# A change to a kernel

A Trainium2 kernel in raw Bass. Each change is traced through the code before it is run; then its result is given, and at the end why.

## The inputs

From the reference program:

~~~python
kernel_name = 'mk_macaron_d2_jaxref_r8_e0b0c8'
~~~

The reference program's inputs, by name, type and shape:

~~~text
L0_attn_x: float32 [4, 512, 128]
L0_attn_wq: float32 [128, 128]
L0_attn_wk: float32 [128, 128]
L0_attn_wv: float32 [128, 128]
L0_attn_out_w: float32 [128, 128]
L0_attn_out_b: float32 [128]
L0_ffn_q_node_w: float32 [15, 128]
L0_ffn_q_node_b: float32 [15]
L0_ffn_q_w1: float32 [16, 128, 64]
L0_ffn_q_b1: float32 [16, 64]
L0_ffn_q_w2: float32 [16, 64, 128]
L0_ffn_q_b2: float32 [16, 128]
L0_ffn_k_node_w: float32 [15, 128]
L0_ffn_k_node_b: float32 [15]
L0_ffn_k_w1: float32 [16, 128, 64]
L0_ffn_k_b1: float32 [16, 64]
L0_ffn_k_w2: float32 [16, 64, 128]
L0_ffn_k_b2: float32 [16, 128]
L0_ffn_v_node_w: float32 [15, 128]
L0_ffn_v_node_b: float32 [15]
L0_ffn_v_w1: float32 [16, 128, 64]
L0_ffn_v_b1: float32 [16, 64]
L0_ffn_v_w2: float32 [16, 64, 128]
L0_ffn_v_b2: float32 [16, 128]
L1_attn_norm_w: float32 [128]
L1_attn_W_in: float32 [128, 512]
L1_attn_conv_w: float32 [256, 4]
L1_attn_conv_b: float32 [256]
L1_attn_W_x: float32 [256, 96]
L1_attn_W_dt: float32 [64, 256]
L1_attn_b_dt: float32 [256]
L1_attn_A_log: float32 [256, 16]
L1_attn_D: float32 [256]
L1_attn_W_out: float32 [256, 128]
L1_ffn_gate_w: float32 [8, 128]
L1_ffn_gate_bias: float32 [8]
L1_ffn_w1: float32 [8, 256, 128]
L1_ffn_w2: float32 [8, 128, 256]
L1_ffn_w3: float32 [8, 256, 128]
L1_ffn_sw1: float32 [256, 128]
L1_ffn_sw2: float32 [128, 256]
L1_ffn_sw3: float32 [256, 128]
~~~

## The kernel

This version passes the check below. Parts that the changes do not touch are left out, as marked.

~~~python
from contextlib import ExitStack
import numpy as np
import concourse.bass as bass
from concourse import mybir
F32 = mybir.dt.float32
F32R = mybir.dt.float32r
BF16 = mybir.dt.bfloat16
ALU = mybir.AluOpType
ACT = mybir.ActivationFunctionType
AX_X = mybir.AxisListType.X
P = 128
T = 512
NT = T // P
# ... lines 14 to 18 left out
EXPERTS, MLPS = 8, 9
MSTEPS = MLPS * 2
HEADS, DH, SLOTS = 16, 8, 6
NSTATE, NHALF = 16, 2
EPS = 1e-5
LEAF_SCALE = float(np.float32(1.0) / np.sqrt(P).astype(np.float32))
HEAD_SCALE = float(1.0 / np.sqrt(np.float32(DH)))
LAYERS = ["ffn", "mha", "ffn", "moe", "mamba", "moe"]
# ... lines 27 to 36 stand in the diff
    def __init__(self, sem, kind, per, step=1):
        self.sem, self.kind, self.per, self.step = sem, kind, per, step
        self.made = 0
    def by(self, instruction):
        self.made += 1
        instruction.then_inc(self.sem, self.step)
    def at(self, k, i):
        assert 0 <= i < self.per and 0 <= k < COUNT[self.kind]
        return (k * self.per + i + 1) * self.step
    def whole(self):
        assert self.made == self.per * COUNT[self.kind], (self.made, self.per, self.kind)
def program(nc, A, out):
    with ExitStack() as ctx:
        def sb(name, shape, dt=F32, stack=ctx):
            return stack.enter_context(nc.sbuf_tensor(name, shape, dt))
        def sem(name):
            return ctx.enter_context(nc.semaphore(name))
        bank = ctx.enter_context(nc.psum_tensor("bank", [P, 8, T], F32))
# ... lines 55 to 57 left out
        aw = [sb(f"aw_{s}", [P, 5, P], F32R) for s in "hl"]
        win = [sb(f"win_{s}", [P, 4, P], F32R) for s in "hl"]
        rw = [sb(f"rw_{s}", [P, 96 + EXPERTS], F32R) for s in "hl"]
# ... lines 61 to 79 stand in the diff
        pick = sb("pick", [96, 32], BF16)
        X = sb("X", [P, 2, NT, P])
# ... lines 82 to 89 left out
        st = sb("st", [P, NT, 6])
        mv = sb("mv", [P, NT, 2])
        small = sb("small", [P, 8, NT])
        lnv, y0, ve, y2, rstd, gmax, gsum, grec = (small[:, i, :] for i in range(8))
        gbuf = sb("gbuf", [P, 8, NT, EXPERTS])
        glog, gexp, gsc, gbi, grank, gcmb, gr1, gr2 = (gbuf[:, i] for i in range(8))
        cparts = sb("cparts", [P, NT, 96], BF16)
# ... lines 97 to 124 left out
        s = ExitStack()
        a_q = sb("a_q", [P, HEADS // 2, T], BF16, s)
# ... lines 127 to 144 stand in the diff
        n_sz = sb("n_sz", [P, NHALF, T], F32, s)
        n_dtr = sb("n_dtr", [64, T], F32, s)
# ... lines 147 to 155 left out
        s.close()
# ... lines 157 to 164 stand in the diff
            return signals[-1]
        loaded = sem("loaded")
        split_done = sem("split_done")
        setup_done = sem("setup_done")
        pair_done = sem("pair_done")
        dve_set = sem("dve_set")
        unit_done = sem("unit_done")
# ... lines 172 to 178 stand in the diff
        r_rsq = sig("r_rsq", "mamba", 1)
# ... lines 180 to 188 left out
        e_sub = sig("e_sub", "moe", 1)
        e_exp = sig("e_exp", "moe", 1)
# ... lines 191 to 213 left out
        m_hi = sig("m_hi", "moe", MSTEPS)
        m_lo = sig("m_lo", "moe", MSTEPS)
# ... lines 216 to 249 stand in the diff
        n_cvs = sig("n_cvs", "mamba", 2)
# ... lines 251 to 276 left out
        kth = [sum(1 for v in UNITS[:u] if v[0] == UNITS[u][0]) for u in range(len(UNITS))]
        NU = len(UNITS)
        def unit_end(eng, j, u):
            eng.drain().then_inc(unit_done, 1)
            if u < NU - 1:
                eng.wait_ge(unit_done, 4 * (u + 1))
            else:
# ... lines 284 to 290 stand in the diff
        def _(sp):
# ... lines 292 to 298 stand in the diff
            sp.dma_start(biasw[0:32, :], A["leaf_mask"]).then_inc(loaded, 16)
            sp.wait_ge(split_done, 7)
            sp.wait_ge(dve_set, 6)
            sp.dma_start(stage_b[:], A["bias"]).then_inc(loaded, 16)
            with sp.Fori(0, PAIRS) as j:
                for p in range(2):
                    sp.dma_start(X[:, p], A["x"][bass.ds(j * 2 + p, 1)].rearrange("o t p d -> p (o t) d")) \
                        .then_inc(x_in, 16)
                for u, (kind, p) in enumerate(UNITS):
# ... lines 308 to 337 stand in the diff
                sp.wait_ge(x_out, 32)
                sp.sem_clear(range(numbers[0], numbers[-1] + 1))
                sp.sem_inc(pair_done, 1)
# ... lines 341 to 356 stand in the diff
                            pool.wait_ge(a_fill.sem, a_fill.at(k, 1 - odd))
# ... lines 358 to 368 stand in the diff
                        n_a1.by(nc.gpsimd.tensor_scalar(n_low[:], n_u[:], -0.5, 1.0, ALU.mult, ALU.add))
                        pool.wait_ge(n_a1.sem, n_a1.at(k, 0))
                        n_lows.by(nc.gpsimd.tensor_tensor(n_low[:], n_low[:], n_u[:], ALU.mult))
                        for n in range(2 * NSTATE):
# ... lines 373 to 375 left out
                            if n >= 2:
# ... lines 377 to 382 stand in the diff
            act.wait_ge(loaded, 16 * NLOAD)
            for dst, src in ((fw1, stage_w[0]), (fw2, stage_w[1]), (aw, stage_w[2]), (win, stage_w[3]),
                             (rw, stage_w[4]), (mw, stage_w[5])):
                nc.scalar.activation(dst[0][:], src[:], ACT.Copy).then_inc(split_done, 1)
            nc.scalar.activation(amat[:], amat[:], ACT.Exp).then_inc(split_done, 1)
# ... lines 388 to 390 left out
            nc.scalar.activation(amat[:], amat[:], ACT.Copy).then_inc(setup_done, 1)
            act.wait_ge(setup_done, 3)
            def prologue(j, u, stage):
                if u == NU:
# ... lines 395 to 421 stand in the diff
                        act.wait_ge(f_s1.sem, f_s1.at(k, i))
# ... lines 423 to 442 left out
            def probs(j, k, qt):
                act.wait_ge(f_max.sem, f_max.at(k, qt))
                if qt >= 2:
                    act.wait_ge(f_ptr.sem, f_ptr.at(k, qt - 2))
                f_prob.by(act.activation(f_p[:, qt % 2, :], bank[:, 5, :], ACT.Exp, bias=f_s[:, 1, qt:qt + 1],
                                         scale=LEAF_SCALE, accum_out=f_s[:, 2, qt:qt + 1]))
            def copy_pT(j, k, qt):
                act.wait_ge(f_ptr.sem, f_ptr.at(k, qt))
                f_pok.by(act.activation(f_pT[:, :, qt * P:(qt + 1) * P],
                                        bank[:, 6, :].rearrange("p (t q) -> p t q", t=NT), ACT.Copy))
            def moe(j, u, k):
                for i in range(MSTEPS + 1):
# ... lines 455 to 464 left out
                    if i in ACT_STAGES:
                        prologue(j, u + 1, ACT_STAGES[i])
                act.wait_ge(m_s2.sem, m_s2.at(k, MSTEPS - 1))
# ... lines 468 to 485 stand in the diff
                    act.wait_ge(a_s2.sem, a_s2.at(k, s_))
                    if s_ >= 4:
                        act.wait_ge(a_pv.sem, a_pv.at(k, (s_ - 4) // 2))
# ... lines 489 to 503 stand in the diff
                    n_xps.by(act.activation(n_xp[:, m, 3:3 + T], bank[:, m, :], ACT.Copy))
# ... lines 505 to 522 left out
                for n in range(NSTATE):
# ... lines 524 to 531 left out
                    if n in ACT_STAGES:
                        prologue(j, u + 1, ACT_STAGES[n])
                act.wait_ge(n_o.sem, n_o.at(k, 0))
# ... lines 535 to 541 stand in the diff
                    {"ffn": ffn, "moe": moe, "mha": mha, "mamba": mamba}[kind](j, u, kth[u])
                    unit_end(act, j, u)
        @block.vector
        def _(dve):
            V = nc.vector
            dve.wait_ge(loaded, 16 * NLOAD)
            for n, (dst, src) in enumerate(((fw1, stage_w[0]), (fw2, stage_w[1]), (aw, stage_w[2]), (win, stage_w[3]),
                                            (rw, stage_w[4]), (mw, stage_w[5]))):
                dve.wait_ge(split_done, n + 1)
                V.tensor_tensor(dst[1][:], src[:], dst[0][:].bitcast(F32), ALU.subtract).then_inc(dve_set, 1)
            dve.wait_ge(loaded, 16 * (NLOAD + 1))
            count = [6]
            def set_step(ins):
                count[0] += 1
                ins.then_inc(dve_set, 1)
# ... lines 557 to 563 left out
            V.memset(ve, 1.0).then_inc(setup_done, 1)
            dve.wait_ge(setup_done, 3)
            steps = [0]
            def step(j, ins):
                steps[0] += 1
                ins.then_inc(dve_step, 1)
                dve.wait_ge(dve_step, steps[0])
# ... lines 571 to 578 left out
            def prologue(j, u, stage):
                if u == NU:
                    return
                kind, p = UNITS[u]
                k = kth[u]
                if stage == "stats":
                    if u < 2:
# ... lines 586 to 598 stand in the diff
                        ins = V.tensor_scalar(xn[:, p, t, :], X[:, p, t, :], mv[:, t, 0:1], rstd[:, t:t + 1],
                                              ALU.subtract, ALU.mult)
# ... lines 601 to 611 left out
                if stage == "rms" and kind == "mamba":
                    dve.wait_ge(r_rsq.sem, r_rsq.at(k, 0))
                    dve.wait_ge(r_var.sem, r_var.at(k, 0))
                    newton(j)
                    for t in range(NT):
                        ins = V.tensor_scalar(xm[p][:, t, :], xn[:, p, t, :], rstd[:, t:t + 1], None, ALU.mult)
# ... lines 618 to 622 left out
                    g_xl.by(V.scalar_tensor_tensor(xT[1][:, p, :], bank[:, 7, :], norm_w if kind == "mamba" else 1.0,
                                                   xT[0][:, p, :].bitcast(F32), ALU.mult, ALU.subtract))
# ... lines 625 to 665 left out
            def add_rows(j, p, src, scale=1.0):
                V.scalar_tensor_tensor(flat(X[:, p]), src, scale, flat(X[:, p]), ALU.mult, ALU.add)
# ... lines 668 to 692 left out
            def score_max(j, k, qt):
                dve.wait_ge(f_sco.sem, f_sco.at(k, qt))
                step(j, V.tensor_reduce(f_s[:, 0, qt:qt + 1], bank[:, 5, :], AX_X, ALU.max))
                f_max.by(V.tensor_scalar(f_s[:, 1, qt:qt + 1], f_s[:, 0, qt:qt + 1], -LEAF_SCALE, None, ALU.mult))
            def moe(j, u, k, p):
                for i in range(MSTEPS):
# ... lines 699 to 710 left out
                    if i in DVE_STAGES:
                        prologue(j, u + 1, DVE_STAGES[i])
# ... lines 713 to 753 stand in the diff
                for m in range(2):
# ... lines 755 to 757 left out
                    for c in range(1, 4):
                        ins = V.scalar_tensor_tensor(n_cv[:, m, :], n_xp[:, m, c:c + T], conv_w[:, m, c:c + 1],
# ... lines 760 to 769 left out
                for m in range(2):
                    dve.wait_ge(n_abss.sem, n_abss.at(k, m))
                    ins = V.tensor_scalar(n_pos[:, m, :], bank[:, m, :], b_dt[:, m:m + 1], 0.0, ALU.add, ALU.max)
# ... lines 773 to 821 left out
        def _(pe):
# ... lines 823 to 830 left out
            def rows(dst, src, idn):
                for t in range(NT):
                    ins = nc.tensor.transpose(dst(t), src(t), idn)
                return ins
            def back(b, src):
                return rows(lambda t: bank[:, b, t * P:(t + 1) * P], lambda t: src[:, t * P:(t + 1) * P], ident[:])
            def prologue(j, u, stage):
                if u == NU:
                    return
                kind, p = UNITS[u]
                k = kth[u]
                if stage == "turn":
                    pe.wait_ge(g_xn.sem, g_xn.at(u, 0))
                    src = xm[p] if kind == "mamba" else xn[:, p]
                    g_tr.by(rows(lambda t: bank[:, 7, t * P:(t + 1) * P], lambda t: src[:, t, :], ident[:]))
                if kind == "ffn":
                    if stage == "first":
                        pe.wait_ge(g_xl.sem, g_xl.at(u, 0))
                        t_sc.by(product(bank[0:96, 7, :], [rw[0][:, 0:96], rw[1][:, 0:96]], xs(p)))
                    if stage == "second":
                        pe.wait_ge(t_bit.sem, t_bit.at(k, 0))
                        t_cnt.by(mm(bank[:, 7, :], tree[:, 0, :], dbit[:], start=True, stop=True))
                    if stage in ("third", "fourth"):
                        t = ("third", "fourth").index(stage) + 1
                        pe.wait_ge(t_sel.sem, t_sel.at(k, t - 1))
                        t_cnt.by(mm(bank[:, 7, :], tree[:, t, :], dbit[:], start=True, stop=True))
                if kind == "moe":
                    if stage == "first":
                        pe.wait_ge(g_xl.sem, g_xl.at(u, 0))
                        for t in range(NT):
                            x = [xT[c][:, p, t * P:(t + 1) * P] for c in range(2)]
                            ins = product(bank[:, 7, t * EXPERTS:(t + 1) * EXPERTS], x,
                                          [rw[0][:, 96:104], rw[1][:, 96:104]])
                        e_log.by(ins)
                    if stage == "third":
                        pe.wait_ge(e_prt.sem, e_prt.at(k, 0))
                        tr = bank[0:96, 7, 0:T // 2].bitcast(BF16)
                        e_tr.by(rows(lambda t: tr[:, t * P:(t + 1) * P], lambda t: cparts[:, t, :], identb))
# ... lines 869 to 931 left out
            def moe(j, u, k, p):
# ... lines 933 to 956 left out
                pe.wait_ge(m_ts.sem, m_ts.at(k, 2 * EXPERTS - 1))
                pe.wait_ge(m_hs.sem, m_hs.at(k, MSTEPS - 1))
                m_ytr.by(back(0, m_yT))
            def mha(j, u, k, p):
                x = xs(p)
                ready(j, u)
                for n in range(4):
                    a_proj.by(product(bank[:, n, :], [aw[c][:, n, :] for c in range(2)], x))
                for t in range(NT):
# ... lines 966 to 1011 stand in the diff
                        pe.wait_ge(a_e2.sem, a_e2.at(k, 2 * q_ + 1))
                        if kt == 0 and g >= 1:
                            pe.wait_ge(a_osb.sem, a_osb.at(k, g - 1))
                        for c in range(4):
                            ring = (2 * q_ + c // 2) % 4
# ... lines 1017 to 1036 stand in the diff
                for n in range(4):
                    n_in.by(product(bank[:, n, :], [win[c][:, n, :] for c in range(2)], x))
                pe.wait_ge(n_sil.sem, n_sil.at(k, 3))
                for n, (b, c0, c1) in enumerate(((4, 0, 64), (5, 64, 160))):
                    for m in range(2):
                        ins = mm(bank[0:c1 - c0, b, :], wx[:, m, c0:c1], n_xc[:, m, :], start=m == 0, stop=m == 1)
# ... lines 1043 to 1079 left out
def constants():
    f, half = np.float32, P // 2
# ... lines 1082 to 1085 left out
    rope = np.stack([np.concatenate([cos, cos]), np.concatenate([-sin, sin])], 1)
    eye = np.eye(P, dtype=f)
    later = np.arange(P)[None, :] > np.arange(P)[:, None]
    mask_qk = np.where(later, f(-1e9), f(0))
# ... lines 1090 to 1101 left out
    thr = np.full(P, -0.5, f)
# ... lines 1103 to 1109 left out
        for leaf in range(LEAVES):
            big[leaf, t * M1 * P + leaf * LEAF_W:t * M1 * P + (leaf + 1) * LEAF_W] = -2.0 ** 100
# ... lines 1112 to 1120 stand in the diff
        got = []
        for _ in range(3):
# ... lines 1123 to 1129 left out
    for n, part in enumerate(parts(slopes)):
# ... lines 1131 to 1133 left out
    for n, part in enumerate(parts(-slopes[:, None] * pos[None, :])):
        q_rows[9 + n] = part
# ... lines 1136 to 1150 stand in the diff
    for t, n in enumerate("qkv"):
        fw1[:, t] = a[f"L0_ffn_{n}_w1"].transpose(1, 0, 2).reshape(P, -1)
# ... lines 1153 to 1163 left out
    for e in range(MLPS):
        w1, w2, w3 = (a[f"L1_ffn_w{n}"][e] if e < EXPERTS else a[f"L1_ffn_sw{n}"] for n in (1, 2, 3))
        mw[:, e, 0:2] = w1.T.reshape(P, 2, P)
# ... lines 1167 to 1183 stand in the diff
    d["gate_b"] = np.broadcast_to(a["L1_ffn_gate_bias"], (P, EXPERTS))
# ... lines 1185 to 1201 left out
~~~

## The check

Each version is built for the chip and then run in the instruction-level simulator with its race detector on. The run must end, and the outputs must be finite and agree with the reference within bounds. A version can fail by a data race, a semaphore race, a deadlock, NaN or inf, wrong values, a read of memory that it has not written, or a refusal by the build. The simulator fills memory that was never written with NaN and refuses most reads of bytes that still belong to an earlier tile. The race detector takes semaphore waits and drains, with what follows from them, as order. Queue order serves between TensorE's matmuls and transposes, except in the row-tile case below; on another engine it does not order a compute instruction's write after an earlier compute instruction's read, whatever the distance. It also counts as data races, when nothing orders them, two engines on one PSUM bank and 32-partition quadrant, reads included; two matmuls from different row tiles of one tiling mode into one bank and quadrant; and two Pool instructions in which different Q7 cores both read or both write the same 16 partitions, the cores being counted from each operand's start partition. A wait on an engine's compute instruction covers its earlier compute instructions. Most reads of SBUF or PSUM bytes last written under another tensor's name are refused, padding included.

## Change 1, to the kernel above

~~~diff
--- before.py
+++ after.py
@@ -27,10 +27,11 @@
 UNITS = [(kind, batch) for kind in LAYERS for batch in range(2)]
 COUNT = {kind: sum(1 for u in UNITS if u[0] == kind) for kind in LAYERS}
 COUNT["unit"] = len(UNITS)
-Q_PARTS = [0, 0, 1, 0, 2, 1]
-K_PARTS = [0, 1, 0, 2, 0, 1]
+PART_RUNS = [(0, 3, 0), (3, 2, 1), (5, 1, 2)]
+MAX2 = 11
 DVE_STAGES = {1: "stats", 3: "rows", 5: "rms", 8: "low", 10: "first", 12: "second", 14: "third", 16: "fourth"}
-ACT_STAGES = {2: "guess", 4: "rms", 7: "high", 11: "exp"}
+ACT_STAGES = {7: "high"}
+POOL_STAGES = {1: "guess", 3: "rms", 10: "exp"}
 PE_STAGES = {6: "turn", 9: "first", 11: "second", 13: "third", 15: "fourth"}
 MAX_ROW = SLOTS * DH
 class Signal:
@@ -61,19 +62,21 @@
         biasw = sb("biasw", [P, TREES * (M1 * P + P)], BF16)
         b1w = biasw[:, 0:TREES * M1 * P].rearrange("p (t n) -> p t n", t=TREES)
         b2w = biasw[:, TREES * M1 * P:].rearrange("p (t n) -> p t n", t=TREES)
-        owT = sb("owT", [P, 4, P])
+        owT = sb("owT", [P, P])
+        out_b = sb("out_b", [P, P])
+        half = sb("half", [P, NT, EXPERTS])
+        euler = sb("euler", [P, NT, EXPERTS])
         wx = sb("wx", [P, NHALF, 160])
         wdt = sb("wdt", [64, NHALF, P])
         wout = sb("wout", [P, NHALF, P])
         col = sb("col", [P, 20])
-        leaf_thr, node_b, norm_w, eps, out_b = (col[:, i:i + 1] for i in range(5))
+        leaf_thr, node_b, norm_w = (col[:, i:i + 1] for i in range(3))
         conv_w = col[:, 5:13].rearrange("p (m c) -> p m c", m=NHALF)
         conv_b, b_dt, d_skip = col[:, 13:15], col[:, 15:17], col[:, 17:19]
         amat = sb("amat", [P, NHALF, NSTATE])
         gate_b = sb("gate_b", [P, EXPERTS])
         tri = sb("tri", [P, EXPERTS, EXPERTS])
         ident = sb("ident", [P, P])
-        spread = sb("spread", [P, P])
         cbf = sb("cbf", [P, 3, P], BF16)
         identb, mask_qk, mask_kq = cbf[:, 0, :], cbf[:, 1, :], cbf[:, 2, :]
         tree = sb("tree", [96, TREES, P], BF16)
@@ -127,18 +130,17 @@
         a_k = sb("a_k", [P, HEADS, T], BF16, s)
         a_v = sb("a_v", [P, NT, HEADS, 32], F32, s)
         a_p = sb("a_p", [P, 4, 2, T], F32, s)
-        a_o = sb("a_o", [P, T], F32, s)
         rope = sb("rope", [P, 2, T], F32, s)
-        a_mx = sb("a_mx", [P, NT, HEADS], F32, s)
-        a_mr = sb("a_mr", [P, NT, HEADS], F32, s)
-        a_mp = sb("a_mp", [P, NT, 3, HEADS], BF16, s)
-        a_mT = sb("a_mT", [48, T], BF16, s)
+        a_mx = sb("a_mx", [P, 2, NT, 8], F32, s)
+        a_mr = sb("a_mr", [P, NT, 8], F32, s)
+        a_mp = sb("a_mp", [P, 2, NT, 3, 8], BF16, s)
+        a_mT = sb("a_mT", [24, 2, T], BF16, s)
+        a_rec = sb("a_rec", [P, NT, 4], F32, s)
         s.close()
-        a_rec, a_on = rope[:, 0, :], rope[:, 1, :]
-        a_yT = a_rec
+        a_o, a_rows = rope[:, 0, :], rope[:, 1, :].rearrange("p (t f) -> p t f", t=NT)
         a_rot = [[a_p[:, side, 0, :], a_p[:, side, 1, :]] for side in range(2)]
-        a_part = [[a_p[:, 2 + side, c // 2, :].bitcast(BF16)[:, (c % 2) * T:(c % 2 + 1) * T] for c in range(3)]
-                  for side in range(2)]
+        a_parts = [a_p[:, 2 + side].rearrange("p a t -> p (a t)").bitcast(BF16)[:, 0:3 * T]
+                   .rearrange("p (c t) -> p c t", c=3) for side in range(2)]
         s = ExitStack()
         n_xp = sb("n_xp", [P, NHALF, T + 4], F32, s)
         n_xc = sb("n_xc", [P, NHALF, T], F32, s)
@@ -157,8 +159,8 @@
         n_cv = n_cor = n_hc
         n_abs, n_u, n_ln, n_low, n_pos = n_db, n_h, n_da, n_cs, n_dtx
         n_yT = n_cs[:, 0, :]
-        parts_dram = nc.dram_tensor("parts_dram", [2, 3, P, T], BF16, kind="Internal").ap()
-        max_dram = nc.dram_tensor("max_dram", [48, T], BF16, kind="Internal").ap()
+        parts_dram = nc.dram_tensor("parts_dram", [2, 2, 3, P // 2, T], BF16, kind="Internal").ap()
+        max_dram = nc.dram_tensor("max_dram", [2, 24, T], BF16, kind="Internal").ap()
         signals = []
         def sig(name, kind, per, step=1):
             signals.append(Signal(sem(name), kind, per, step))
@@ -172,7 +174,6 @@
         x_in = sem("x_in")
         x_out = sem("x_out")
         dve_step = sem("dve_step")
-        act_step = sem("act_step")
         g_var = sig("g_var", "unit", 1)
         g_rsq = sig("g_rsq", "unit", 1)
         r_var = sig("r_var", "mamba", 1)
@@ -216,34 +217,34 @@
         m_s2 = sig("m_s2", "moe", MSTEPS)
         m_y = sig("m_y", "moe", 1)
         m_ytr = sig("m_ytr", "moe", 1)
-        SLOT1 = [(0, 8 * i, 8) for i in range(2)] + [(1, 4 * i, 4) for i in range(4)] + \
-                [(qt, 2 * i, 2) for qt in (2, 3) for i in range(8)]
+        SLOT1 = [(qt, h, n) for qt, n in ((0, 4), (1, 2), (2, 1), (3, 1)) for h in range(0, 8, n)]
+        NS1, NS2 = len(SLOT1), 4 * NT * 2
         a_proj = sig("a_proj", "mha", 5)
         a_rotd = sig("a_rotd", "mha", 2)
         a_prt = sig("a_prt", "mha", 6)
         a_res = sig("a_res", "mha", 4)
         a_fill = sig("a_fill", "mha", 3)
         a_vok = sig("a_vok", "mha", 1)
-        a_wr = sig("a_wr", "mha", 6, 16)
-        a_ld = sig("a_ld", "mha", 4 * SLOTS, 16)
-        a_cst = sig("a_cst", "mha", 5, 16)
-        a_s1 = sig("a_s1", "mha", len(SLOT1))
-        a_m1 = sig("a_m1", "mha", len(SLOT1))
-        a_mpt = sig("a_mpt", "mha", 1)
-        a_mtr = sig("a_mtr", "mha", 1)
-        a_mok = sig("a_mok", "mha", 1)
-        a_mwr = sig("a_mwr", "mha", 1, 16)
-        a_mld = sig("a_mld", "mha", 2, 16)
-        NS2 = 4 * NT * 2
+        a_wr = sig("a_wr", "mha", 4, 16)
+        a_ld = sig("a_ld", "mha", 12, 16)
+        a_rld = sig("a_rld", "mha", 1, 16)
+        a_cst = sig("a_cst", "mha", 4, 16)
+        a_s1 = sig("a_s1", "mha", 2 * NS1)
+        a_m1 = sig("a_m1", "mha", 2 * NS1)
+        a_mpt = sig("a_mpt", "mha", 2)
+        a_mtr = sig("a_mtr", "mha", 2)
+        a_mok = sig("a_mok", "mha", 2)
+        a_mwr = sig("a_mwr", "mha", 2, 16)
+        a_mld = sig("a_mld", "mha", 4, 16)
         a_s2 = sig("a_s2", "mha", NS2)
         a_e2 = sig("a_e2", "mha", NS2)
         a_pv = sig("a_pv", "mha", 4 * NT)
         a_osb = sig("a_osb", "mha", 4)
-        a_rep = sig("a_rep", "mha", 4)
+        a_otr = sig("a_otr", "mha", 4)
         a_norm = sig("a_norm", "mha", 4)
-        a_out = sig("a_out", "mha", 4)
-        a_y = sig("a_y", "mha", 1)
-        a_ytr = sig("a_ytr", "mha", 1)
+        a_ctr = sig("a_ctr", "mha", 1)
+        a_cok = sig("a_cok", "mha", 1)
+        a_out = sig("a_out", "mha", 1)
         n_in = sig("n_in", "mamba", 4)
         n_fill = sig("n_fill", "mamba", 1)
         n_xps = sig("n_xps", "mamba", 2)
@@ -284,7 +285,7 @@
                 eng.wait_ge(pair_done, j + 1)
         def flat(ap):
             return ap.rearrange("p a b -> p (a b)")
-        numbers = [x.num for x in (unit_done, x_in, x_out, dve_step, act_step)] + [x.sem.num for x in signals]
+        numbers = [x.num for x in (unit_done, x_in, x_out, dve_step)] + [x.sem.num for x in signals]
         assert numbers == list(range(unit_done.num, unit_done.num + len(numbers)))
         block = ctx.enter_context(nc.Block())
         @block.sync
@@ -292,7 +293,7 @@
             weights = [(stage_w[0], "fw1"), (stage_w[1], "fw2"), (stage_w[2], "aw"), (stage_w[3], "win"),
                        (stage_w[4], "rw"), (stage_w[5], "mw")]
             rest = [(owT, "owT"), (wx, "wx"), (wdt, "wdt"), (wout, "wout"), (col, "col"), (amat, "a_log"),
-                    (gate_b, "gate_b"), (tri, "tri"), (ident, "ident"), (spread, "spread"),
+                    (gate_b, "gate_b"), (tri, "tri"), (ident, "ident"), (out_b, "out_b"),
                     (cbf, "cbf"), (tree, "tree"), (pick, "pick")]
             for dst, name in weights + rest:
                 sp.dma_start(dst[:], A[name]).then_inc(loaded, 16)
@@ -308,30 +309,36 @@
                     k = kth[u]
                     if kind == "mha":
                         sp.wait_ge(unit_done, 4 * u)
-                        a_cst.by(sp.dma_start(rope[:], A["rope"]))
+                        a_rld.by(sp.dma_start(rope[:], A["rope"]))
                         for odd in range(2):
                             r = 64 * odd + MAX_ROW
                             a_cst.by(sp.dma_start(a_q[r:r + 16], A["q_rows"][:, odd]))
                             a_cst.by(sp.dma_start(a_k[r:r + 16, odd::2], A["k_rows"][:, odd]))
                         for side in range(2):
-                            for c in range(3):
-                                sp.wait_ge(a_prt.sem, a_prt.at(k, 3 * side + c))
-                                a_wr.by(sp.dma_start(parts_dram[side, c], a_part[side][c]))
-                            sp.wait_ge(a_wr.sem, a_wr.at(k, 3 * side + 2))
-                            for slot in range(SLOTS):
-                                which = (Q_PARTS, K_PARTS)[side][slot]
-                                src = parts_dram[side, which].rearrange("(h o d) t -> o d h t", o=2, d=DH)
-                                for odd in range(2):
+                            sp.wait_ge(a_prt.sem, a_prt.at(k, 3 * side + 2))
+                            for odd in range(2):
+                                a_wr.by(sp.dma_start(parts_dram[side, odd].rearrange("c r t -> r c t"),
+                                                     a_parts[side][64 * odd:64 * odd + 64]))
+                            sp.wait_ge(a_wr.sem, a_wr.at(k, 2 * side + 1))
+                            for odd in range(2):
+                                src = parts_dram[side, odd].rearrange("c (d h) t -> c d h t", d=DH)
+                                for slot, n, part in PART_RUNS:
                                     r = 64 * odd + DH * slot
-                                    dst = a_q[r:r + DH] if side == 0 else a_k[r:r + DH, odd::2]
-                                    a_ld.by(sp.dma_start(dst, src[odd]))
-                        sp.wait_ge(a_mok.sem, a_mok.at(k, 0))
-                        a_mwr.by(sp.dma_start(max_dram, a_mT[:]))
-                        sp.wait_ge(a_mwr.sem, a_mwr.at(k, 0))
-                        for odd in range(2):
-                            r = 64 * odd + MAX_ROW
-                            a_mld.by(sp.dma_start(a_q[r:r + 3],
-                                                  max_dram.rearrange("(c h o) t -> o c h t", c=3, o=2)[odd]))
+                                    if side == 0:
+                                        rows = src[part].rearrange("d h t -> (d h t)").unsqueeze(0) \
+                                            .to_broadcast([n, DH * (HEADS // 2) * T])
+                                        dst = a_q[r:r + n * DH].rearrange("r h t -> r (h t)")
+                                    else:
+                                        rows, dst = src[0:n].rearrange("c d h t -> (c d) h t"), a_k[r:r + n * DH, odd::2]
+                                    a_ld.by(sp.dma_start(dst, rows))
+                        for part in range(2):
+                            sp.wait_ge(a_mok.sem, a_mok.at(k, part))
+                            a_mwr.by(sp.dma_start(max_dram[part], a_mT[:, part]))
+                            sp.wait_ge(a_mwr.sem, a_mwr.at(k, part))
+                            for odd in range(2):
+                                r = 64 * odd + MAX_ROW
+                                a_mld.by(sp.dma_start(a_q[r:r + 3, 4 * part:4 * part + 4],
+                                                      max_dram[part].rearrange("(c h o) t -> o c h t", c=3, o=2)[odd]))
                 sp.wait_ge(unit_done, 4 * NU)
                 for p in range(2):
                     sp.dma_start(out[bass.ds(j * 2 + p, 1)].rearrange("o t p d -> p (o t) d"), X[:, p]).then_inc(x_out, 16)
@@ -341,16 +348,39 @@
         NLOAD = 20
         @block.gpsimd
         def _(pool):
-            with ExitStack():
-                pool.memset(cparts[:], 0.0).then_inc(setup_done, 1)
+            pool.memset(half[:], -0.5)
+            pool.memset(euler[:], float(np.exp(np.float32(1.0))))
+            pool.memset(cparts[:], 0.0).then_inc(setup_done, 1)
+            pool.wait_ge(setup_done, 3)
+            def prologue(u, stage):
+                if u == NU:
+                    return
+                kind, p = UNITS[u]
+                k = kth[u]
+                if stage == "guess":
+                    pool.wait_ge(g_var.sem, g_var.at(u, 0))
+                    g_rsq.by(nc.gpsimd.tensor_tensor(y0, ve, half[:, :, 0], ALU.pow))
+                if stage == "rms" and kind == "mamba":
+                    pool.wait_ge(r_var.sem, r_var.at(k, 0))
+                    r_rsq.by(nc.gpsimd.tensor_tensor(y0, ve, half[:, :, 0], ALU.pow))
+                if stage == "exp" and kind == "moe":
+                    pool.wait_ge(e_sub.sem, e_sub.at(k, 0))
+                    e_exp.by(nc.gpsimd.tensor_tensor(gexp, euler[:], glog, ALU.pow))
             with pool.Fori(0, PAIRS) as j:
+                prologue(0, "guess")
+                prologue(0, "exp")
                 for u, (kind, p) in enumerate(UNITS):
                     k = kth[u]
+                    if kind == "ffn":
+                        for stage in POOL_STAGES.values():
+                            prologue(u + 1, stage)
                     if kind == "moe":
                         for i in range(MSTEPS):
                             pool.wait_ge(m_hi.sem, m_hi.at(k, i))
                             m_lo.by(nc.gpsimd.tensor_tensor(m_hh[1][:, i % 3, :], m_h[:, i % 3, :],
                                                             m_hh[0][:, i % 3, :].bitcast(F32), ALU.subtract))
+                            if i in POOL_STAGES:
+                                prologue(u + 1, POOL_STAGES[i])
                     if kind == "mha":
                         a_fill.by(nc.gpsimd.memset(a_v[:, :, :, DH:32], 1.0))
                         for odd in (1, 0):
@@ -358,11 +388,8 @@
                             other = a_k[64 * (1 - odd):64 * (1 - odd) + 64, odd::2]
                             a_fill.by(nc.gpsimd.memset(other.bitcast(F32), 0.0))
                         pool.wait_ge(a_fill.sem, a_fill.at(k, 2))
-                        for side in range(2):
-                            for c in range(2):
-                                pool.wait_ge(a_prt.sem, a_prt.at(k, 3 * side + c))
-                                full = a_rot[side][0]
-                                a_res.by(nc.gpsimd.tensor_tensor(full, full, a_part[side][c], ALU.subtract))
+                        for stage in POOL_STAGES.values():
+                            prologue(u + 1, stage)
                     if kind == "mamba":
                         n_fill.by(nc.gpsimd.memset(n_xp[:, :, 0:3], 0.0))
                         pool.wait_ge(n_us.sem, n_us.at(k, 0))
@@ -377,6 +404,8 @@
                                 pool.wait_ge(n_ya.sem, n_ya.at(k, n - 2))
                             n_hcs.by(nc.gpsimd.tensor_tensor(n_hc[:, m, :], n_h[:, m, :], n_cs[:, n // 2 % 2, :],
                                                              ALU.mult))
+                            if m == 1 and n // 2 in POOL_STAGES:
+                                prologue(u + 1, POOL_STAGES[n // 2])
                     unit_end(pool, j, u)
         @block.scalar
         def _(act):
@@ -395,27 +424,10 @@
                     return
                 kind, p = UNITS[u]
                 k = kth[u]
-                if stage == "guess":
-                    act.wait_ge(g_var.sem, g_var.at(u, 0))
-                    act.activation(lnv, mv[:, :, 1], ACT.Ln, bias=eps).then_inc(act_step, 1)
-                    chain_act(j)
-                    g_rsq.by(act.activation(y0, lnv, ACT.Exp, scale=-0.5))
-                if stage == "rms" and kind == "mamba":
-                    act.wait_ge(r_var.sem, r_var.at(k, 0))
-                    act.activation(lnv, ve, ACT.Ln).then_inc(act_step, 1)
-                    chain_act(j)
-                    r_rsq.by(act.activation(y0, lnv, ACT.Exp, scale=-0.5))
                 if stage == "high":
                     act.wait_ge(g_tr.sem, g_tr.at(u, 0))
                     g_xh.by(act.activation(xT[0][:, p, :], bank[:, 7, :], ACT.Copy,
                                            scale=norm_w if kind == "mamba" else 1.0))
-                if stage == "exp" and kind == "moe":
-                    act.wait_ge(e_sub.sem, e_sub.at(k, 0))
-                    e_exp.by(act.activation(gexp, glog, ACT.Exp))
-            steps = [0]
-            def chain_act(j):
-                steps[0] += 1
-                act.wait_ge(act_step, steps[0])
             def ffn(j, u, k):
                 for i in range(STEPS + 1):
                     if i < STEPS:
@@ -468,18 +480,16 @@
                 m_y.by(act.activation(m_yT[:], bank[:, 6, :], ACT.Copy))
             def mha(j, u, k):
                 for side in range(2):
-                    full = a_rot[side][0]
                     for c in range(3):
                         if c == 0:
                             act.wait_ge(a_rotd.sem, a_rotd.at(k, side))
                         else:
                             act.wait_ge(a_res.sem, a_res.at(k, 2 * side + c - 1))
-                        a_prt.by(act.activation(a_part[side][c], full, ACT.Copy))
+                        a_prt.by(act.activation(a_parts[side][:, c, :], a_rot[side][0], ACT.Copy))
                 for stage in ACT_STAGES.values():
                     prologue(j, u + 1, stage)
-                act.wait_ge(a_mtr.sem, a_mtr.at(k, 0))
-                a_mok.by(act.activation(a_mT[:], bank[0:48, 4, 0:T // 2].bitcast(BF16), ACT.Copy))
-                act.wait_ge(a_wr.sem, a_wr.at(k, 5))
+                max_rows(k, 0)
+                act.wait_ge(a_wr.sem, a_wr.at(k, 3))
                 for s_ in range(NS2):
                     g, kt = s_ // (2 * NT), s_ // 2 % NT
                     w = T - kt * P
@@ -489,15 +499,20 @@
                     b = 2 * (s_ % 2)
                     a_e2.by(act.activation(a_p[:, s_ % 4, :, 0:w], bank[:, b:b + 2, 0:w], ACT.Exp))
                     if s_ % 8 == 3 and g >= 1:
-                        heads_out(j, k, g - 1)
-                heads_out(j, k, 3)
-                act.wait_ge(a_out.sem, a_out.at(k, 3))
-                a_y.by(act.activation(a_yT, bank[:, 5, :], ACT.Identity, bias=out_b))
-            def heads_out(j, k, g):
+                        heads_out(k, g - 1)
+                    if s_ == MAX2:
+                        max_rows(k, 1)
+                heads_out(k, 3)
+                act.wait_ge(a_ctr.sem, a_ctr.at(k, 0))
+                a_cok.by(act.activation(a_o, bank[:, 4, :], ACT.Copy))
+            def max_rows(k, part):
+                act.wait_ge(a_mtr.sem, a_mtr.at(k, part))
+                a_mok.by(act.activation(a_mT[:, part], bank[0:24, 7, 0:T // 2].bitcast(BF16), ACT.Copy))
+            def heads_out(k, g):
                 act.wait_ge(a_pv.sem, a_pv.at(k, NT * g + NT - 1))
                 if g >= 1:
-                    act.wait_ge(a_norm.sem, a_norm.at(k, g - 1))
-                a_osb.by(act.activation(a_o[:], bank[:, 6, :], ACT.Copy))
+                    act.wait_ge(a_otr.sem, a_otr.at(k, g - 1))
+                a_osb.by(act.activation(a_o, bank[:, 6, :], ACT.Copy))
             def mamba(j, u, k):
                 for m in range(2):
                     act.wait_ge(n_in.sem, n_in.at(k, m))
@@ -535,7 +550,6 @@
                 act.wait_ge(n_hcs.sem, n_hcs.at(k, 2 * NSTATE - 1))
                 n_oc.by(act.activation(n_yT, bank[:, 6, :], ACT.Copy))
             with act.Fori(0, PAIRS) as j:
-                steps[0] = 0
                 for stage in ACT_STAGES.values():
                     prologue(j, 0, stage)
                 for u, (kind, p) in enumerate(UNITS):
@@ -586,13 +600,10 @@
                         dve.wait_ge(x_in, 32)
                     stats(j, X[:, p])
                     for t in range(NT):
-                        ins = V.bn_aggr(mv[:, t, :], st[:, t, :])
-                        if t < NT - 1:
-                            step(j, ins)
-                    g_var.by(ins)
+                        step(j, V.bn_aggr(mv[:, t, :], st[:, t, :]))
+                    g_var.by(V.tensor_scalar(ve, mv[:, :, 1], EPS, None, ALU.add))
                 if stage == "rows":
                     dve.wait_ge(g_var.sem, g_var.at(u, 0))
-                    step(j, V.tensor_scalar(ve, mv[:, :, 1], EPS, None, ALU.add))
                     dve.wait_ge(g_rsq.sem, g_rsq.at(u, 0))
                     newton(j)
                     for t in range(NT):
@@ -713,41 +724,54 @@
                 dve.wait_ge(m_ytr.sem, m_ytr.at(k, 0))
                 add_rows(j, p, bank[:, 0, :], 0.5)
             def mha(j, u, k, p):
-                dve.wait_ge(a_cst.sem, a_cst.at(k, 4))
+                V.tensor_tensor(X[:, p], X[:, p], out_b[:].unsqueeze(1).to_broadcast([P, NT, P]), ALU.add)
+                dve.wait_ge(a_rld.sem, a_rld.at(k, 0))
                 for side in range(2):
                     s_ = HEAD_SCALE if side == 0 else 1.0
                     for c in range(2):
                         dve.wait_ge(a_proj.sem, a_proj.at(k, 2 * side + c))
-                        step(j, V.scalar_tensor_tensor(a_rot[side][c], bank[:, 2 * side + c, :], s_, rope[:, c, :],
-                                                       ALU.mult, ALU.mult))
+                        ins = V.scalar_tensor_tensor(a_rot[side][c], bank[:, 2 * side + c, :], s_, rope[:, c, :],
+                                                     ALU.mult, ALU.mult)
+                    step(j, ins)
                     a_rotd.by(V.tensor_tensor(a_rot[side][0], a_rot[side][0], a_rot[side][1], ALU.add))
-                dve.wait_ge(a_proj.sem, a_proj.at(k, 4))
-                a_vok.by(V.tensor_copy(a_v[:, :, :, 0:DH], bank[:, 4, :].rearrange("p (t h d) -> p t h d", t=NT, d=DH)))
-                for s_, (qt, h0, nh) in enumerate(SLOT1):
+                    residual(k, side, 0)
+                    if side == 1:
+                        dve.wait_ge(a_proj.sem, a_proj.at(k, 4))
+                        a_vok.by(V.tensor_copy(a_v[:, :, :, 0:DH],
+                                               bank[:, 4, :].rearrange("p (t h d) -> p t h d", t=NT, d=DH)))
+                    residual(k, side, 1)
+                for stage in DVE_STAGES.values():
+                    prologue(j, u + 1, stage)
+                maxima(k, range(NS1))
+                max_parts(j, k, 0)
+                maxima(k, range(NS1, 2 * NS1))
+                max_parts(j, k, 1)
+                for g in range(4):
+                    dve.wait_ge(a_otr.sem, a_otr.at(k, g))
+                    src = bank[:, 7, :].rearrange("p (t c w) -> p t c w", t=NT, c=4)
+                    step(j, V.reciprocal(a_rec[:], src[:, :, :, DH]))
+                    a_norm.by(V.tensor_tensor(a_rows[:, :, 32 * g:32 * g + 32].rearrange("p t (c d) -> p t c d", d=DH),
+                                              src[:, :, :, 0:DH], a_rec[:].unsqueeze(3).to_broadcast([P, NT, 4, DH]),
+                                              ALU.mult))
+                dve.wait_ge(a_out.sem, a_out.at(k, 0))
+                add_rows(j, p, bank[:, 5, :])
+            def residual(k, side, c):
+                dve.wait_ge(a_prt.sem, a_prt.at(k, 3 * side + c))
+                a_res.by(V.tensor_tensor(a_rot[side][0], a_rot[side][0], a_parts[side][:, c, :], ALU.subtract))
+            def maxima(k, which):
+                for s_ in which:
+                    part, (qt, h0, nh) = s_ // NS1, SLOT1[s_ % NS1]
+                    w = (qt + 1) * P
                     dve.wait_ge(a_s1.sem, a_s1.at(k, s_))
-                    w = (qt + 1) * P
-                    b = 2 * (s_ % 2)
-                    if qt < 2:
-                        src = bank[:, b:b + 2, :].rearrange("p b (h w) -> p (b h) w", w=w)
-                    else:
-                        src = bank[:, b:b + 2, 0:w]
-                    a_m1.by(V.tensor_reduce(a_mx[:, qt, h0:h0 + nh], src, AX_X, ALU.max, negate=True))
-                    if s_ in DVE_STAGES:
-                        prologue(j, u + 1, DVE_STAGES[s_])
-                dve.wait_ge(a_m1.sem, a_m1.at(k, len(SLOT1) - 1))
-                step(j, V.tensor_copy(a_mp[:, :, 0, :], a_mx[:]))
-                step(j, V.tensor_tensor(a_mr[:], a_mx[:], a_mp[:, :, 0, :], ALU.subtract))
-                step(j, V.tensor_copy(a_mp[:, :, 1, :], a_mr[:]))
-                step(j, V.tensor_tensor(a_mx[:], a_mr[:], a_mp[:, :, 1, :], ALU.subtract))
-                a_mpt.by(V.tensor_copy(a_mp[:, :, 2, :], a_mx[:]))
-                for g in range(4):
-                    dve.wait_ge(a_rep.sem, a_rep.at(k, g))
-                    step(j, V.reciprocal(a_rec, bank[:, 4, :]))
-                    if g >= 1:
-                        dve.wait_ge(a_out.sem, a_out.at(k, g - 1))
-                    a_norm.by(V.tensor_tensor(a_on, a_o[:], a_rec, ALU.mult))
-                dve.wait_ge(a_ytr.sem, a_ytr.at(k, 0))
-                add_rows(j, p, bank[:, 4, :])
+                    src = bank[:, 4 + s_ % 2, 0:nh * w].rearrange("p (h w) -> p h w", w=w)
+                    a_m1.by(V.tensor_reduce(a_mx[:, part, qt, h0:h0 + nh], src, AX_X, ALU.max, negate=True))
+            def max_parts(j, k, part):
+                dve.wait_ge(a_m1.sem, a_m1.at(k, part * NS1 + NS1 - 1))
+                step(j, V.tensor_copy(a_mp[:, part, :, 0, :], a_mx[:, part]))
+                step(j, V.tensor_tensor(a_mr[:], a_mx[:, part], a_mp[:, part, :, 0, :], ALU.subtract))
+                step(j, V.tensor_copy(a_mp[:, part, :, 1, :], a_mr[:]))
+                step(j, V.tensor_tensor(a_mx[:, part], a_mr[:], a_mp[:, part, :, 1, :], ALU.subtract))
+                a_mpt.by(V.tensor_copy(a_mp[:, part, :, 2, :], a_mx[:, part]))
             def mamba(j, u, k, p):
                 V.tensor_tensor(X[:, p], X[:, p], xn[:, p], ALU.add)
                 dve.wait_ge(n_fill.sem, n_fill.at(k, 0))
@@ -966,46 +990,36 @@
                     ins = product(bank[:, 4, t * P:(t + 1) * P], [xT[c][:, p, t * P:(t + 1) * P] for c in range(2)],
                                   [aw[c][:, 4, :] for c in range(2)])
                 a_proj.by(ins)
-                pe.wait_ge(a_ld.sem, a_ld.at(k, 4 * SLOTS - 1))
-                pe.wait_ge(a_cst.sem, a_cst.at(k, 4))
+                for stage in PE_STAGES.values():
+                    prologue(j, u + 1, stage)
+                pe.wait_ge(a_ld.sem, a_ld.at(k, 11))
+                pe.wait_ge(a_cst.sem, a_cst.at(k, 3))
                 pe.wait_ge(a_fill.sem, a_fill.at(k, 2))
-                pe.wait_ge(a_rotd.sem, a_rotd.at(k, 1))
-                for s_, (qt, h0, nh) in enumerate(SLOT1):
-                    if s_ >= 2:
-                        pe.wait_ge(a_m1.sem, a_m1.at(k, s_ - 2))
-                    w = (qt + 1) * P
-                    for n in range(nh):
-                        h = h0 + n
-                        if qt < 2:
-                            per = T // w
-                            b, c0 = 2 * (s_ % 2) + n // per, n % per * w
-                        else:
-                            b, c0 = 2 * (s_ % 2) + n, 0
-                        mm(bank[:, b, c0:c0 + w], a_q[:, h // 2, qt * P:(qt + 1) * P], a_k[:, h, 0:w],
-                           start=True, stop=False)
-                        ins = mm(bank[:, b, c0 + qt * P:c0 + w], identb, mask_qk, start=False, stop=True)
-                    a_s1.by(ins)
-                    if s_ in PE_STAGES:
-                        prologue(j, u + 1, PE_STAGES[s_])
-                pe.wait_ge(a_mpt.sem, a_mpt.at(k, 0))
                 pe.wait_ge(a_vok.sem, a_vok.at(k, 0))
-                tr = bank[0:48, 4, 0:T // 2].bitcast(BF16)
-                a_mtr.by(rows(lambda t: tr[:, t * P:(t + 1) * P], lambda t: flat(a_mp[:, t]), identb))
-                pe.wait_ge(a_m1.sem, a_m1.at(k, len(SLOT1) - 1))
-                pe.wait_ge(a_mld.sem, a_mld.at(k, 1))
+                for s_ in range(NS1):
+                    score_slot(k, s_)
+                turn_max(k, 0)
+                done = NS1
                 for s_ in range(NS2 + 3):
                     if s_ < NS2:
-                        g, kt, half = s_ // (2 * NT), s_ // 2 % NT, s_ % 2
+                        g, kt, pair = s_ // (2 * NT), s_ // 2 % NT, s_ % 2
                         w = T - kt * P
+                        if s_ % (NS2 // 2) == 0:
+                            pe.wait_ge(a_mld.sem, a_mld.at(k, 1 + 2 * (s_ // (NS2 // 2))))
                         if s_ >= 2:
                             pe.wait_ge(a_e2.sem, a_e2.at(k, s_ - 2))
                         for n in range(2):
-                            h = 4 * g + 2 * half + n
+                            h = 4 * g + 2 * pair + n
                             b = 2 * (s_ % 2) + n
                             mm(bank[:, b, 0:w], a_k[:, h, kt * P:(kt + 1) * P], a_q[:, h // 2, kt * P:T],
                                start=True, stop=False)
                             ins = mm(bank[:, b, 0:P], identb, mask_kq, start=False, stop=True)
                         a_s2.by(ins)
+                    while done < min(2 * NS1, NS1 + 2 * (s_ + 1)):
+                        score_slot(k, done)
+                        done += 1
+                    if s_ == MAX2:
+                        turn_max(k, 1)
                     if s_ >= 3 and s_ % 2 == 1:
                         q_ = (s_ - 3) // 2
                         g, kt = divmod(q_, NT)
@@ -1017,20 +1031,39 @@
                             ins = mm(bank[32 * c:32 * c + 32, 6, kt * P:T], a_v[:, kt, 4 * g + c, :],
                                      a_p[:, ring, c % 2, 0:T - kt * P], start=kt == 0, stop=kt == NT - 1)
                         a_pv.by(ins)
-                        if kt == 2 and g >= 1:
-                            head_rows(j, k, g - 1)
-                head_rows(j, k, 3)
-                pe.wait_ge(a_y.sem, a_y.at(k, 0))
-                a_ytr.by(back(4, a_yT))
-            def head_rows(j, k, g):
+                        if kt == 1 and g >= 1:
+                            head_rows(k, g - 1)
+                head_rows(k, 3)
+                pe.wait_ge(a_norm.sem, a_norm.at(k, 3))
+                pe.wait_ge(a_m1.sem, a_m1.at(k, 2 * NS1 - 1))
+                a_ctr.by(rows(lambda t: bank[:, 4, t * P:(t + 1) * P], lambda t: a_rows[:, t, :], ident[:]))
+                pe.wait_ge(a_cok.sem, a_cok.at(k, 0))
+                for t in range(NT):
+                    ins = mm(bank[:, 5, t * P:(t + 1) * P], a_o[:, t * P:(t + 1) * P], owT[:], start=True, stop=True)
+                a_out.by(ins)
+            def score_slot(k, s_):
+                part, (qt, h0, nh) = s_ // NS1, SLOT1[s_ % NS1]
+                w = (qt + 1) * P
+                b = 4 + s_ % 2
+                if s_ >= 2:
+                    pe.wait_ge(a_m1.sem, a_m1.at(k, s_ - 2))
+                for n in range(nh):
+                    h = 8 * part + h0 + n
+                    mm(bank[:, b, n * w:(n + 1) * w], a_q[:, h // 2, qt * P:(qt + 1) * P], a_k[:, h, 0:w],
+                       start=True, stop=False)
+                    ins = mm(bank[:, b, n * w + qt * P:(n + 1) * w], identb, mask_qk, start=False, stop=True)
+                a_s1.by(ins)
+            def turn_max(k, part):
+                pe.wait_ge(a_mpt.sem, a_mpt.at(k, part))
+                tr = bank[0:24, 7, 0:T // 2].bitcast(BF16)
+                a_mtr.by(rows(lambda t: tr[:, t * P:(t + 1) * P], lambda t: flat(a_mp[:, part, t]), identb))
+            def head_rows(k, g):
                 pe.wait_ge(a_osb.sem, a_osb.at(k, g))
                 if g == 0:
-                    pe.wait_ge(a_mok.sem, a_mok.at(k, 0))
+                    pe.wait_ge(a_mok.sem, a_mok.at(k, 1))
                 else:
                     pe.wait_ge(a_norm.sem, a_norm.at(k, g - 1))
-                a_rep.by(mm(bank[:, 4, :], spread[:], a_o[:], start=True, stop=True))
-                pe.wait_ge(a_norm.sem, a_norm.at(k, g))
-                a_out.by(mm(bank[:, 5, :], owT[:, g, :], a_on, start=g == 0, stop=g == 3))
+                a_otr.by(back(7, a_o))
             def mamba(j, u, k, p):
                 x = xs(p)
                 ready(j, u)
@@ -1112,9 +1145,6 @@
     pick = np.zeros((96, 32), f)
     for c in range(3):
         pick[32 * c:32 * c + 32] = np.eye(32, dtype=f)
-    spread = np.zeros((P, P), f)
-    for c in range(4):
-        spread[32 * c + DH, 32 * c:32 * c + 32] = 1
     tri = np.broadcast_to(np.tril(np.ones((EXPERTS, EXPERTS), f), -1), (P, EXPERTS, EXPERTS))
     bf = np.dtype("bfloat16")
     def parts(v):
@@ -1136,15 +1166,17 @@
         k_rows[9 + n] = 1
     def by_parity(rows):
         return rows.reshape(16, HEADS // 2, 2, T).transpose(0, 2, 1, 3).astype(bf)
-    return {"rope": rope, "ident": eye, "spread": spread, "tri": tri,
+    return {"rope": rope, "ident": eye, "tri": tri,
             "cbf": np.stack([eye, mask_qk, mask_kq], 1).astype(bf), "tree": tree.astype(bf), "leaf_mask": big.astype(bf),
             "pick": pick.astype(bf), "q_rows": by_parity(q_rows), "k_rows": by_parity(k_rows)}, thr
 def layouts(a):
     const, thr = constants()
+    by_dim = np.arange(P).reshape(HEADS // 2, 2, DH).transpose(1, 2, 0).reshape(-1)
     f = np.float32
     def zeros(*shape):
         return np.zeros(shape, f)
     d = dict(const)
+    d["rope"] = const["rope"][by_dim]
     d["x"] = a["L0_attn_x"].reshape(BATCHES, NT, P, P)
     fw1, fw2, bias = zeros(P, TREES, M1 * P), zeros(P, TREES, M1, P), zeros(P, TREES * (M1 * P + P))
     rw, col = zeros(P, 96 + EXPERTS), zeros(P, 20)
@@ -1167,17 +1199,17 @@
         mw[:, e, 2:4] = w3.T.reshape(P, 2, P)
         mw[:, e, 4:6] = w2.T.reshape(2, P, P).transpose(1, 0, 2)
     wq, wk, wv = (a[f"L0_attn_w{n}"].T for n in "qkv")
-    d["aw"] = np.stack([wq, np.roll(wq, P // 2, 1), wk, np.roll(wk, P // 2, 1), wv], 1)
-    ow = zeros(4, 32, 4, P)
-    ow[:, 0:DH] = a["L0_attn_out_w"].T.reshape(4, 4, DH, P).transpose(1, 2, 0, 3)
-    d["owT"] = ow.reshape(P, 4, P)
+    d["aw"] = np.stack([wq[:, by_dim], np.roll(wq, P // 2, 1)[:, by_dim], wk[:, by_dim],
+                        np.roll(wk, P // 2, 1)[:, by_dim], wv], 1)
+    d["owT"] = a["L0_attn_out_w"].T
+    d["out_b"] = np.broadcast_to(a["L0_attn_out_b"], (P, P))
     d["win"] = a["L1_attn_W_in"].reshape(P, 4, P)
     wx = a["L1_attn_W_x"].reshape(NHALF, P, 96).transpose(1, 0, 2)
     d["wx"] = np.concatenate([wx[:, :, 0:64]] + [wx[:, :, 64:96]] * 3, 2)
     d["wdt"] = a["L1_attn_W_dt"].reshape(64, NHALF, P)
     d["wout"] = a["L1_attn_W_out"].reshape(NHALF, P, P).transpose(1, 0, 2)
     d["a_log"] = a["L1_attn_A_log"].reshape(NHALF, P, NSTATE).transpose(1, 0, 2)
-    col[:, 0], col[:, 2], col[:, 3], col[:, 4] = thr, a["L1_attn_norm_w"], EPS, a["L0_attn_out_b"]
+    col[:, 0], col[:, 2] = thr, a["L1_attn_norm_w"]
     col[:, 5:13] = a["L1_attn_conv_w"].reshape(NHALF, P, 4).transpose(1, 0, 2).reshape(P, 8)
     for at, name in ((13, "conv_b"), (15, "b_dt"), (17, "D")):
         col[:, at:at + 2] = a[f"L1_attn_{name}"].reshape(NHALF, P).T
~~~

### Trace

1. Hunks in order.
   - Constants: `PART_RUNS`, `MAX2 = 11`; ACT keeps "high", and `POOL_STAGES` takes guess/rms/exp.
   - Buffers: `owT` shrinks; `out_b`, `half`, `euler` are new; `spread` goes.
   - mha arena: `a_o` and `a_rows` alias `rope`; `a_mx`, `a_mp`, `a_mT` are split by half; `a_rec` is new.
   - DRAM scratch is reshaped, `act_step` is dropped, mha signals are recounted.
   - SP: run-wise part loads and two max round trips.
   - Pool: `pow` prologue. ACT: prologue cut, `max_rows`. DVE: residuals, early bias, `ve`, transposed normalisation.
   - PE: score slots in banks 4/5, max turn and head rows in bank 7, context in 4, output in 5.
   - Host: `by_dim` permutation.

2. Counts. `SLOT1` has 2+4+8+8 = 22 entries, so `NS1` = 22, `a_s1` is 44, `NS2` is 32. `a_ld` is 2 sides × 2 parities × 3 runs = 12; `a_wr` 4, `a_cst` 4, `a_mld` 4, `a_res` 4. `e_exp` comes for u+1 = 6, 7, 10, 11, which is four moe units; `r_rsq` for 8 and 9; `g_rsq` once before the loop and eleven times inside. `rest` still has 13 entries: 6+13+1 = 20 = `NLOAD`. All match.

3. Are `half` and `euler` visible to Pool's later reads, with no increment of their own? The cparts memset increments `setup_done`, then `pool.wait_ge(setup_done, 3)` needs all three increments (Pool, ACT, DVE). A wait on a compute instruction covers its engine's earlier compute instructions, so both memsets are closed. All start at partition 0, so the cores match.

4. Can the Pool prologue deadlock? In moe, Pool at i=1 issues `m_lo`, then waits `g_var`; DVE makes it at its stage 1 and waits `g_rsq` at stage 3. "rms" on Pool is at 3, DVE consumes at 5. "exp" is at 10; DVE "first" is at 10, PE "first" at 9, DVE "second" at 12. The lines producing `e_sub` and `r_var` are left out. Printed order gives no cycle. In mha Pool has only fills before these waits.

5. `ve` and `y0` hazards: DVE writes `ve` and signals `g_var`; Pool waits, reads, writes `y0`; DVE waits `g_rsq` before newton. The next `ve` write follows DVE's own `step` on each `bn_aggr`, which covers newton's earlier reads. Pool's read was covered by `g_rsq`. Ordered.

6. Part layout. `by_dim` gives row 64·odd + 8·d + h for original (2h+odd)·8+d. The roll by 64 is taken before the permutation and rope rows are permuted likewise, so rotation pairs survive. Q slots get parts 0,0,0,1,1,2 and K slots 0,1,2,0,1,0: the same six products as the old lists.

7. Q load shapes: for n=3, source is `[3, 32768]` with a zero-step outer dim, destination `[24, 4096]`. Both hold 98304 elements, and flat order (copy, d, h, t) equals (row, h, t). Would a differing shape be refused? The Trainium skill permits a repeated source; it does not say that the two sides must have equal shapes. The values line up; builder acceptance stays a residual risk. K's `(c d)` merges since 64·T = 8·(8·T).

8. Residual chain on DVE. `residual(side, 0)` waits `a_prt`, which ACT issues after `a_rotd`, so the in-place read has its producer. ACT waits `a_res` before the next copy. ACT later overwrites `a_p` only after `a_wr.at(k, 3)`, which implies that all part copies and DRAM writes ended. One `step` after c=1 covers c=0 too.

9. DMA semaphores shared by several transfers: does a partial count pass early? `a_wr.at(k,1)` is waited when only two are issued; `a_ld` and `a_cst` are waited at full count. `a_mld.at(k,1)` is waited at s_=0, while half 1's loads need `turn_max(k, 1)`, issued by PE at s_=11. No other DMA can fill the count.

10. Removed PE wait on `a_rotd`: banks 0-3 are rewritten in pass two. The new `a_vok` comes after `a_rotd(1)` on DVE, so its wait covers those PSUM reads. Bank 4's V projection is also read by then.

11. Score slots: slot s uses bank 4+s%2 and waits `a_m1(s-2)`. Widths are 4×128, 2×256, 384, 512, all within one bank. Each start group closes before the next opens. Part 1 runs two slots per s_, reaching 44 at s_=10; `turn_max(k,1)` at 11 therefore has all its inputs.

12. Bank 7. PE prologue uses it first; DVE's prologue precedes `a_mpt(0)`, which `turn_max(k,0)` waits on, and DVE "low" follows ACT's "high" read. ACT's read of half 0 is behind `a_mok(0)`, SP's `a_mld` and PE's s_=0 wait. `head_rows(0)` at q_=5, s_=13, waits `a_mok(1)`; later ones wait `a_norm(g-1)`. No unordered reader remains.

13. Progress at s_=11: PE issues `a_s2(11)`, then the max turn, then q_=4 waits `a_osb(0)`. ACT does `a_e2(11)`, `heads_out(0)` needing `a_pv(3)` from s_=9, then `max_rows(1)`. DVE reaches `a_mpt(1)` without ACT. s_=16 waits `a_mld(3)`, supplied after `a_mok(1)`. s_=19 waits `a_osb(1)`, for which ACT needs `a_pv(7)` from s_=17 and `a_otr(0)` from 13. The last `heads_out(3)` needs `a_pv(15)` from s_=33. No cycle.

14. Aliases in rope. ACT's first `a_o` write follows its `a_rotd(1)` wait, hence DVE's rope reads. Later writes wait `a_otr(g-1)`; `a_cok` waits `a_ctr`, after the last `a_otr`. DVE's `a_rows` writes come after its own stepped reads. `a_rec` is rewritten only after `a_otr(g+1)`, itself behind `a_norm(g)`.

15. Normalisation: transposed columns are 32c+w, w=8 being the ones-column sum. `a_rows` column 32g+8c+d is head 4g+c, natural order, so plain `out_w.T` fits. DVE takes one PSUM input there, which is legal. Bias enters X before `add_rows`, with many DVE waits between.

16. Max rows: (c, h, o) with h=4 addresses heads 8·part+2h+o and lands in `a_q` columns 4·part+h. Pass one reads them for that half before `a_mtr`. Clean write-after-read.

17. Weighing: no certain fault appears. The riskiest access is bank 7's reuse, closed by `pe.wait_ge(a_mok.sem, a_mok.at(k, 1))` and the `a_norm` waits; the unequal Q DMA shapes are the leading way to a build refusal. Forecast: it should pass.

Verdict before the run: it passes the check (chance of passing: 77 in 100).

### Result

The version passed the check.

## Why change 1 passed

A near version failed with a semaphore race:

~~~text
SemaphoreRace: SP (I-104) waits for semaphore $158 a_wr >= 16, which can be met by SP (I-101) (incremented it to 16) and also by SP (I-102) (incremented it to 32): on hardware the wait may pass after either.
~~~

From that version to this one:

~~~diff
--- before.py
+++ after.py
@@ -320,6 +320,6 @@
                                 a_wr.by(sp.dma_start(parts_dram[side, odd].rearrange("c r t -> r c t"),
                                                      a_parts[side][64 * odd:64 * odd + 64]))
+                            sp.wait_ge(a_wr.sem, a_wr.at(k, 2 * side + 1))
                             for odd in range(2):
-                                sp.wait_ge(a_wr.sem, a_wr.at(k, 2 * side + odd))
                                 src = parts_dram[side, odd].rearrange("c (d h) t -> c d h t", d=DH)
                                 for slot, n, part in PART_RUNS:
~~~

The weakest place is the DRAM round trip of the parts on SP. For each side two DMAs are issued back to back, one per parity, and both increment `a_wr` by 16. The loads into `a_q` and `a_k` then read `parts_dram` back.

The near version waited inside the second parity loop at `a_wr.at(k, 2 * side + odd)`. For side 0 and odd 0 at k = 0 that is 16 with both DMAs already issued. The message says that the wait can be met by I-101 (to 16) and also by I-102 (to 32); these are likely the two parity writes of side 0.

The passing version has one wait before the loop, `sp.wait_ge(a_wr.sem, a_wr.at(k, 2 * side + 1))`: at k = 0, 32 for side 0 and 64 for side 1, exactly what has been issued by then. It cannot be met with either write outstanding.

The rule is in the message, and the Trainium skill's DMA page supports it: engines finish independently, so two DMAs in flight on one semaphore can fill a count before the first has landed. Stale parts on a chip from the near version are not run. Other shared counts follow the same form, among them `a_ld.at(k, 11)`, `a_cst.at(k, 3)` and `a_mld.at(k, 1)`.

The trace in hindsight. The forecast was right, and step 9 decided it: it asked whether a partial DMA count could pass early and closed that with "`a_wr.at(k,1)` is waited when only two are issued", which is 32 after two increments of 16. That is the point on which the near version failed.

Recounted: 22 slots, 44 score signals, 20 loads, 98304 elements on each side of the Q load, and trips 9, 11, 13, 17, 19 and 33.

The pass settles step 7's doubt for this build: the `[3, 32768]` source into `[24, 4096]` was accepted. Step 4 rested partly on left-out lines for `e_sub` and `r_var`; the run found no deadlock there.

To carry over. When one wait serves several DMAs that share a semaphore, check that its value equals everything issued on that semaphore by then, or that each DMA beyond the count is ordered after the DMAs it counts; otherwise a wait for a lower count can be filled by the later DMA.
